# Graph neural network with SAGE, relational, attention and final SAGE layers

A Trainium2 kernel in raw Bass, and a series of changes to it. Each change is traced through the code, then its result is given.

The kernel keeps node features and a dense adjacency in SBUF and runs its layers as blocks in which each engine has its own instruction stream, ordered by semaphores. The relational layer processes the edges in 34 turns of six groups of 512 edges. For four groups of a turn, Pool gathers source rows into `got` by the indices in `idx`; for the other two, PE picks the rows with `select` matrices into `psum` banks 3 and 4, and they reach `pair_pick` through `picked_T`, except in turn 0, which gathers them. PE multiplies the rows by the one-hots in `hot`, the scalar engine copies each product to `zs`, PE applies the relation weights in `outputs`, and the vector engine adds the windows to `aggT`. Counts such as `s_z`, `s_zs`, `s_got`, `s_selmm` and `s_pT` tell each engine when a slot or bank is filled or free.

## The inputs

The reference program's inputs, by name, type and shape:

~~~text
x: float32 [3125, 64]
src: int32 [103125]
dst: int32 [103125]
edge_attr_8: float32 [103125, 8]
edge_type_16: int32 [103125]
L0_gnn_W1l: float32 [64, 64]
L0_gnn_b1l: float32 [64]
L0_gnn_W1r: float32 [64, 64]
L0_gnn_W2l: float32 [64, 64]
L0_gnn_b2l: float32 [64]
L0_gnn_W2r: float32 [64, 64]
L1_gnn_weight: float32 [16, 64, 64]
L2_gnn_W1: float32 [64, 64]
L2_gnn_a1s: float32 [64]
L2_gnn_a1d: float32 [64]
L2_gnn_b1: float32 [64]
L2_gnn_W2: float32 [64, 64]
L2_gnn_a2s: float32 [64]
L2_gnn_a2d: float32 [64]
L2_gnn_b2: float32 [64]
L2_gnn_W3: float32 [64, 64]
L2_gnn_a3s: float32 [64]
L2_gnn_a3d: float32 [64]
L2_gnn_b3: float32 [64]
L3_gnn_W_self1: float32 [64, 64]
L3_gnn_W_neigh1: float32 [64, 64]
L3_gnn_b1: float32 [64]
L3_gnn_gamma1: float32 [64]
L3_gnn_beta1: float32 [64]
L3_gnn_W_self2: float32 [64, 64]
L3_gnn_W_neigh2: float32 [64, 64]
L3_gnn_b2: float32 [64]
L3_gnn_gamma2: float32 [64]
L3_gnn_beta2: float32 [64]
~~~

## The kernel

This version passes the check below. Parts that the changes do not touch are left out, as marked.

~~~python
import concourse.bass as bass
from concourse import mybir
from contextlib import ExitStack
FP32 = mybir.dt.float32
FP16 = mybir.dt.float16
BF16 = mybir.dt.bfloat16
I32 = mybir.dt.int32
U32 = mybir.dt.uint32
ALU = mybir.AluOpType
ACT = mybir.ActivationFunctionType
AX = mybir.AxisListType
N = 3125
D = 64
E = 103125
P = 125
NT = N // P
NC = 5
TC = NT // NC
CW = N // NC
ET = 128
GT = 4
GE = ET * GT
ACT_TILES = 2
GB = -(-E // GE)
SIX = 6
G = -(-GB // SIX) * SIX
TURNS = G // SIX
assert GB % 2 == 0 and TURNS % 2 == 0
W = 20
AW = N + W + (N + W) % 2
R = 16
KEY_BASE = 1024
SELECTS = 5
OFFSETS = (0, 1, 4, 2, 3, 5)
FETCHED = {0: 0, 1: 1, 3: 2, 4: 3}
PICKED = {2: 0, 5: 1}
TAIL = 20
PAD_DST = 1 << 20
MAGIC = 12582912.0
LO_SCALE = 2048.0
LN_EPS = 1e-5
RING = TC
POOL_SLOTS = [1, 3]
MATS = ["L0_W1l", "L0_W1r", "L0_W2l", "L0_W2r", "G_W1", "G_W2", "G_W3", "S_self1", "S_neigh1", "S_self2", "S_neigh2"]
VECS = ["L0_b1", "L0_b2", "G_as1", "G_as2", "G_as3", "G_ad1", "G_ad2", "G_ad3", "G_b1", "G_b2", "G_b3",
# ... lines 46 to 54 left out
def gnn(nc, x_in, dst_groups, src_groups, src_tiles, dst_tiles, type_tiles, mats_in, vecs_in, rel_in, out):
    ctx = ExitStack()
    with ctx:
        names = set()
        def sem(name, scope=None):
            assert name not in names, name
            names.add(name)
            return (scope or ctx).enter_context(nc.semaphore(name))
        def sb(name, shape, dt, scope=None):
            return (scope or ctx).enter_context(nc.sbuf_tensor(name, shape, dt))
# ... lines 65 to 73 left out
        psum = ctx.enter_context(nc.psum_tensor("psum", [128, 8, 512], FP32))
# ... lines 75 to 91 left out
        key_table = nc.dram_tensor("key_table", [2 * 128, GE], FP16, kind="Internal").ap()
# ... lines 93 to 123 left out
        with block as block:
# ... lines 125 to 140 left out
            def _(pool):
# ... lines 142 to 151 left out
                pool.partition_all_reduce(gstat[:, 3, 1:2], gstat[:, 3, 0:1], 128,
                                          bass.bass_isa.ReduceOp.max).then_inc(s_spanall, 1)
            @block.scalar
            def _(act):
                act.memzero(adj_words[:, zero_cut:]).then_inc(s_zeroed2, 1)
                act.wait_ge(s_zeroed2, 1)
            @block.tensor
            def _(pe):
                pe.wait_ge(s_ident2, 2)
                pe.wait_ge(s_diag, 2)
                pe.matmul(psum[:, 0, 0:256], ones[:, :], diag[:, :, :], start=True, stop=True).then_inc(s_basebc, 1)
            @block.vector
            def _(dve):
# ... lines 165 to 214 left out
        with nc.Fori(0, passes):
            with nc.Block() as block:
# ... lines 217 to 262 left out
                def _(act):
# ... lines 264 to 268 left out
                    def relus(g, half):
                        act.wait_ge(s_sq, g + 1)
                        act.activation(src_hot[:, half, 0:ACT_TILES, :], square[:, half, :, :], ACT.Relu, bias=1.0,
                                       scale=-2.0).then_inc(s_src, 1)
                    def copy_window(g, half, first):
                        act.wait_ge(s_outer, g + 1)
                        if not first:
                            act.wait_ge(s_added, g - 1)
                        act.activation(window[:, half, :], psum[0:P, half, 0:W * NT], ACT.Copy).then_inc(s_window, 1)
                    one_hots(0, 0)
                    relus(0, 0)
                    one_hots(1, 1)
                    relus(1, 1)
                    def groups(i, first):
                        for half in range(2):
                            g = 2 * i + half
# ... lines 285 to 315 left out
        def layer_norm_relu(tag, h, tmp, loops=None, dmas=()):
            s_c, s_var, s_std = sem(tag + "_ln_chain"), sem(tag + "_ln_var"), sem(tag + "_ln_std")
            with nc.Block() as block:
# ... lines 319 to 321 left out
                    def _(sp):
                        for to, origin in dmas:
                            sp.dma_start(to, origin).then_inc(s_moved, 16)
                        sp.wait_ge(s_moved, 16 * len(dmas))
# ... lines 326 to 328 left out
                    def _(pool):
                        flat = adj[:, :, :].rearrange("p t n -> p (t n)")
                        for lo, hi in ((0, TAIL), (TAIL, NT)):
                            if lo == TAIL:
                                pool.wait_ge(s_reload, 16)
                            with pool.Fori(lo, hi) as t:
                                own = flat[:, bass.ds(t * (AW + P), P)]
                                pool.tensor_tensor(own, own, ident[0:P, 0:P], loops).then_inc(s_loops, 1)
                        pool.wait_ge(s_loops, NT)
                @block.vector
                def _(dve):
                    v = nc.vector
                    link = Chain(dve, s_c)
                    link(v.tensor_reduce(stat[:, 0, :], x_sb[:, :, :], AX.X, ALU.add))
                    link(v.tensor_scalar(stat[:, 0, :], stat[:, 0, :], 1.0 / D, None, ALU.mult))
                    link(v.tensor_tensor(tmp, x_sb[:, :, :], over_features(stat[:, 0, :]), ALU.subtract))
                    link(v.tensor_tensor(h, tmp, tmp, ALU.mult))
                    link(v.tensor_reduce(stat[:, 1, :], h, AX.X, ALU.add))
                    v.tensor_scalar(stat[:, 1, :], stat[:, 1, :], 1.0 / D, LN_EPS, ALU.mult, ALU.add).then_inc(s_var, 1)
                    dve.wait_ge(s_std, 1)
                    link(v.reciprocal(stat[:, 3, :], stat[:, 2, :]))
                    link(v.scalar_tensor_tensor(h, tmp, 0.0, over_features(stat[:, 3, :]), ALU.max, ALU.mult))
                @block.scalar
                def _(act):
                    act.wait_ge(s_var, 1)
                    act.activation(stat[:, 2, :], stat[:, 1, :], ACT.Sqrt).then_inc(s_std, 1)
        def sage_layer(tag, h, hT, agg, parts, scale, z, bias, w_agg, w_self, mean, after_chunk=None, column_sums=False):
            s_scaled, s_high, s_split, s_t, s_tc, s_agg, s_aggc, s_z, s_zc, s_c = (sem(f"{tag}_{n}") for n in (
                "features_scaled", "high_parts_ready", "parts_ready", "transposed", "transpose_copied", "aggregated", "aggregate_copied", "projected",
# ... lines 358 to 360 left out
            with nc.Block() as block:
                @block.vector
                def _(dve):
# ... lines 364 to 377 left out
                    for c in range(NC):
                        dve.wait_ge(s_z, c + 1)
                        zc = z[:, c * TC:(c + 1) * TC, :]
                        pa = psum[0:P, 4, 0:TC * D].rearrange("p (t d) -> p t d", d=D)
# ... lines 382 to 393 left out
                def _(act):
                    for c in range(NC):
                        tiles = slice(c * TC, (c + 1) * TC)
                        if scale is None:
                            act.activation(parts[:, tiles, 0:D], h[:, tiles, :], ACT.Copy).then_inc(s_high, 1)
                        else:
                            act.wait_ge(s_scaled, c + 1)
                            act.activation(parts[:, tiles, 0:D], z[:, tiles, :], ACT.Copy,
                                           scale=1.0 / LO_SCALE).then_inc(s_high, 1)
                    for c in range(NC):
                        act.wait_ge(s_agg, c + 1)
                        if c >= 2:
                            act.wait_ge(s_z, c - 1)
                        act.activation(agg[:, c % 2, :].rearrange("p (t q) -> p t q", q=P),
                                       blocks(c % 2)[:, 0:TC, 0:P], ACT.Copy).then_inc(s_aggc, 1)
                        act.wait_ge(s_t, c + 1)
                        act.activation(hT[:, c % 2, :].rearrange("p (t q) -> p t q", q=P),
                                       blocks(3)[0:D, 0:TC, 0:P], ACT.Copy).then_inc(s_tc, 1)
                @block.tensor
                def _(pe):
# ... lines 414 to 432 left out
                    def project(c):
# ... lines 434 to 437 left out
                        for t in range(TC):
# ... lines 439 to 441 left out
                            last = pe.matmul(psum[0:P, 5 if mean else 4, cols], hT[:, c % 2, node], w_self,
                                             start=mean, stop=True)
                        last.then_inc(s_z, 1)
                    def sums_over_nodes(c):
                        pe.wait_ge(s_zc, c + 1)
# ... lines 447 to 461 left out
        adj_saved = nc.dram_tensor("adj_saved", [P, (NT - TAIL) * AW], FP16, kind="Internal").ap()
# ... lines 463 to 465 left out
        with nc.Block() as block:
            @block.sync
            def _(sp):
                sp.dma_start(adj_saved, adj_tail).then_inc(s_spill, 16)
            @block.scalar
            def _(act):
                for name in ("L0_W1l", "L0_W2l", "S_neigh1"):
                    w = mats[D:2 * D, MATS.index(name), :]
                    act.activation(w, w, ACT.Copy, scale=1.0 / LO_SCALE).then_inc(s_wscale, 1)
                act.wait_ge(s_wscale, 3)
        with ExitStack() as scope:
# ... lines 477 to 487 left out
            sage_layer("l0a", h[:, :, :], hT, agg, parts, None, z[:, :, :], vec0("L0_b1"), mat("L0_W1l", 128),
                       mat("L0_W1r"), False, after_chunk=relu_and_squares)
            s_c, s_nrm = sem("l0_norm_chain"), sem("l0_norm")
            with nc.Block() as block:
                @block.vector
                def _(dve):
                    v = nc.vector
                    link = Chain(dve, s_c)
                    dve.wait_ge(s_nrm, 1)
                    link(v.tensor_scalar(stat[:, 1, :], stat[:, 1, :], 1e-12, None, ALU.max))
                    link(v.reciprocal(stat[:, 2, :], stat[:, 1, :]))
                    link(v.tensor_tensor(h[:, :, :], z[:, :, :], over_features(stat[:, 2, :]), ALU.mult))
                @block.scalar
                def _(act):
                    act.activation(stat[:, 1, :], stat[:, 0, :], ACT.Sqrt).then_inc(s_nrm, 1)
            sage_layer("l0b", h[:, :, :], hT, agg, parts, None, z[:, :, :], vec0("L0_b2"), mat("L0_W2l", 128),
                       mat("L0_W2r"), False)
            add_residual(nc, sem("l0_residual"), x_sb, z)
        x_saved = nc.dram_tensor("x_saved", [P, NT * D], FP32, kind="Internal").ap()
        x_flat = x_sb[:, :, :].rearrange("p t d -> p (t d)")
        h_parts = x_flat.bitcast(FP16).rearrange("p (t d) -> p t d", d=2 * D)
        table = nc.dram_tensor("h_table", [N, 2 * D], FP16, kind="Internal").ap()
        with ExitStack() as scope:
# ... lines 511 to 516 left out
            with nc.Block() as block:
                @block.vector
                def _(dve):
                    nc.vector.tensor_scalar(tmp[:, :, :], h[:, :, :], LO_SCALE, None, ALU.mult).then_inc(s_hs, 1)
                    dve.wait_ge(s_hp, 1)
                    dve.wait_ge(s_hs, 1)
                    nc.vector.scalar_tensor_tensor(h_parts[:, :, D:2 * D], h_parts[:, :, 0:D], -LO_SCALE, tmp[:, :, :],
                                                   ALU.mult, ALU.add).then_inc(s_lp, 1)
                    dve.wait_ge(s_lp, 1)
                @block.scalar
                def _(act):
                    act.activation(h_parts[:, :, 0:D], h[:, :, :], ACT.Copy).then_inc(s_hp, 1)
                @block.sync
                def _(sp):
                    sp.wait_ge(s_lp, 1)
                    sp.dma_start(rows[0:cut], h_parts[0:cut, :, :]).then_inc(s_table, 16)
                    sp.dma_start(rows[cut:P], h_parts[cut:P, :, :]).then_inc(s_table, 16)
                    sp.wait_ge(s_table, 32)
                    sp.wait_ge(s_spill, 16)
        with ExitStack() as scope:
            RW = R * W
            aggT = sb("l1_aggT", [D, AW], FP32, scope)
            rel = sb("l1_rel", [2 * D, R, D], FP32, scope)
            idx = sb("l1_idx", [128, 4 * GT], U32, scope)
            idx_first = sb("l1_idx_first", [128, 2 * GT], U32, scope)
            pair_pick = sb("l1_picked", [128, 2, GT, 2 * D], FP16, scope)
            picked_T = sb("l1_picked_T", [2 * D, 2, GE], FP16, scope)
            ident16 = sb("l1_ident16", [128, 128], FP16, scope)
            zs = sb("l1_z", [2 * D, R, SIX, W], FP32, scope)
            col_tab = sb("l1_col_tab", [128, G * GT], FP32, scope)
            free = adj_all[:, TAIL:NT, :].rearrange("p t n -> p (t n)")
            place = 0
            def carve(count):
                nonlocal place
                place += count
                assert place <= (NT - TAIL) * AW
                return free[:, place - count:place]
            select = carve(SELECTS * 2 * GE).rearrange("p (s e) -> p s e", s=SELECTS)
            key_row = carve(2 * 2 * GE)
            got = carve(4 * GT * 2 * D).rearrange("p (g t d) -> p g t d", g=4, t=GT)
            hot_space = carve(3 * GT * RW)
            hot = hot_space.bitcast(BF16).rearrange("p (s t w) -> p s t w", s=3, t=GT)
# ... lines 559 to 563 left out
            with nc.Block() as block:
                @block.sync
                def _(sp):
                    sp.dma_start(rel[0:D, :, :], rel_in).then_inc(s_rel, 16)
                    sp.dma_start(rel[D:2 * D, :, :], rel_in).then_inc(s_rel, 16)
                @block.scalar
                def _(act):
                    act.memzero(aggT[:, AW // 3:2 * (AW // 3)]).then_inc(s_az, 1)
                    act.wait_ge(s_az, 1)
                    act.wait_ge(s_rel, 32)
                    act.activation(rel[D:2 * D, :, :], rel[D:2 * D, :, :], ACT.Copy, scale=1.0 / LO_SCALE).then_inc(s_relc, 1)
                    act.wait_ge(s_relc, 1)
                @block.gpsimd
                def _(pool):
                    pool.iota(ri, pattern=[[1, RW]], base=0, channel_multiplier=0).then_inc(s_iw, 1)
                    pool.memset(aggT[:, 2 * (AW // 3):], 0.0).then_inc(s_pz, 1)
                    pool.wait_ge(s_pz, 1)
                @block.vector
                def _(dve):
                    v = nc.vector
                    link = Chain(dve, s_ic)
                    link(v.memset(aggT[:, 0:AW // 3], 0.0))
                    link(v.memset(pass_off[:, :], 0.0))
                    link(v.tensor_copy(ident16[:, :], ident[:, :]))
                    dve.wait_ge(s_iw, 1)
                    link(v.tensor_copy(rf[:, :], ri))
            s_gc, s_ix0, s_ix, s_tick, s_hot, s_asq, s_ahot, s_z, s_zs, s_sum, s_added, s_sel, s_selmm, s_picked, s_pT, s_turned = (
                sem("l1_" + n, scope) for n in (
                    "pass_chain", "first_indices", "indices_ready", "wait_carrier", "hot_ready", "first_squares", "first_hot_ready",
                    "z_in_psum", "z_copied", "summed", "window_added", "select_ready", "select_used", "picked_copied",
                    "picked_T_copied", "picked_turned"))
            s_got = [sem(f"l1_gathered{k}", scope) for k in range(4)]
            s_first = [sem(f"l1_first_rows{k}", scope) for k in range(2)]
            s_key = sem("l1_keys_in", scope)
            ENG = mybir.EngineType
            LAST = TURNS - 1
            def static(j, value):
                return isinstance(j, int) and j == value
            with nc.Fori(0, passes):
                with nc.Block() as block:
                    @block.sync
                    def _(sp):
                        def keys(j, half):
                            rows = key_table[bass.ds(SIX * j + SIX + 4, 2), :].rearrange("(o g) e -> o (g e)", o=1)
                            sp.dma_start(key_row[0:P, half * 2 * GE:(half + 1) * 2 * GE], rows.to_broadcast([P, 2 * GE]))\
                                .then_inc(s_key, 16)
                        keys(0, 0)
                        sp.wait_ge(s_key, 16)
                        keys(1, 1)
                        with sp.Fori(1, TURNS // 2 - 1) as q:
                            for half in range(2):
                                sp.wait_ge(s_sel, NT * (2 * q - 1 + half) + 1)
                                keys(2 * q + half, half)
                        sp.wait_ge(s_sel, NT * (TURNS - 3) + 1)
                        keys(TURNS - 2, 0)
                    @block.gpsimd
                    def _(pool):
                        def gather(to, index, done):
                            for t in range(GT):
                                pool.indirect_dma_start(
                                    out=to[:, t, :], out_offset=None, in_=table[:, :],
                                    in_offset=bass.IndirectOffsetOnAxis(ap=index[:, t:t + 1], axis=0),
                                ).then_inc(done, 16)
                        def fetch(j):
                            for half in range(2):
                                pool.wait_ge(s_ix, 2 * j + half - 1)
                                pool.sem_inc(s_tick, 1)
                                for k in (2 * half, 2 * half + 1):
                                    gather(got[:, k, :, :], idx[:, k * GT:(k + 1) * GT], s_got[k])
                        pool.tensor_copy(idx[:, :], src_tab[:, 0:4 * GT]).then_inc(s_ix0, 1)
                        pool.tensor_copy(idx_first[:, :], src_tab[:, 4 * GT:6 * GT]).then_inc(s_ix0, 1)
                        pool.wait_ge(s_ix0, 2)
                        pool.sem_inc(s_tick, 1)
                        for k in range(2):
                            gather(got[:, k, :, :], idx[:, k * GT:(k + 1) * GT], s_got[k])
                        gather(pair_pick[:, 0, :, :], idx_first[:, 0:GT], s_first[0])
                        for k in range(2, 4):
                            gather(got[:, k, :, :], idx[:, k * GT:(k + 1) * GT], s_got[k])
                        gather(pair_pick[:, 1, :, :], idx_first[:, GT:2 * GT], s_first[1])
                        with nc.Fori(1, TURNS, engines=[ENG.Pool], head_slot={ENG.Pool: 0}) as j:
                            fetch(j)
                    @block.scalar
                    def _(act):
                        def square(j, pos):
                            slot = pos % 3
                            act.activation(hot[:, slot, 0, :], rf[:, :], ACT.Square, scale=-1.0,
                                           bias=col_tab[:, bass.ds(j * (SIX * GT) + OFFSETS[pos] * GT, 1)]).then_inc(s_asq, 1)
                        def relu(j, pos):
                            slot = pos % 3
                            act.wait_ge(s_asq, SIX * j + pos + 1)
                            act.activation(hot[:, slot, 0, :], hot[:, slot, 0, :], ACT.Relu, scale=-2.0, bias=1.0)\
                               .then_inc(s_ahot, 1)
                        def indices(j, half):
                            cols = slice(half * 2 * GT, (half + 1) * 2 * GT)
                            act.activation(idx[:, cols], src_tab[:, bass.ds((j + 1) * (SIX * GT) + half * 2 * GT, 2 * GT)],
                                           ACT.Copy).then_inc(s_ix, 1)
                        def picked_T_out(j):
                            act.wait_ge(s_selmm, NT * j)
                            for k in range(2):
                                act.activation(picked_T[:, k, :], psum[:, 3 + k, :], ACT.Copy).then_inc(s_pT, 1)
                        def picked_out(j):
                            for k in range(2):
                                act.wait_ge(s_turned, 2 * (j - 1) + k + 1)
                                act.activation(pair_pick[:, k, :, :].rearrange("p t d -> p (t d)"),
                                               psum[:, 5 + k, :], ACT.Copy).then_inc(s_picked, 1)
                        def z_out(j, pos):
                            act.wait_ge(s_z, SIX * j + pos + 1)
                            if pos == 0 and not static(j, 0):
                                act.wait_ge(s_sum, j)
                            act.activation(zs[:, :, pos, :], psum[:, pos % 2, 0:RW].rearrange("p (r w) -> p r w", w=W),
                                           ACT.Copy).then_inc(s_zs, 1)
                        def turn(j):
                            for pos in range(SIX):
                                if pos == 0 and not static(j, 0):
                                    picked_T_out(j)
                                if pos == 1 and not static(j, 0):
                                    picked_out(j)
                                later = (j, pos + 2) if pos + 2 < SIX else (j + 1, pos + 2 - SIX)
                                if not (static(j, LAST) and pos + 2 >= SIX):
                                    square(*later)
                                z_out(j, pos)
                                if pos in (1, 4) and not static(j, LAST):
                                    indices(j, 0 if pos == 1 else 1)
                                if not (static(j, LAST) and pos + 2 >= SIX):
                                    relu(*later)
                        act.wait_ge(s_gc, 7)
                        for pos in range(2):
                            square(0, pos)
                            relu(0, pos)
                        turn(0)
                        with nc.Fori(1, LAST, engines=[ENG.Activation], head_slot={ENG.Activation: 0}) as j:
                            turn(j)
                        turn(LAST)
                    @block.tensor
                    def _(pe):
                        def z(j, pos):
                            n = SIX * j + pos
                            slot, bank = pos % 3, pos % 2
                            pe.wait_ge(s_hot, n + 1)
                            pe.wait_ge(s_ahot, n + 1)
                            if pos in FETCHED:
                                pe.wait_ge(s_got[FETCHED[pos]], 16 * GT * (j + 1))
                                rows = got[:, FETCHED[pos], :, :]
                            else:
                                if static(j, 0):
                                    pe.wait_ge(s_first[PICKED[pos]], 16 * GT)
                                else:
                                    pe.wait_ge(s_picked, 2 * (j - 1) + PICKED[pos] + 1)
                                rows = pair_pick[:, PICKED[pos], :, :]
                            if not (static(j, 0) and pos < 2):
                                pe.wait_ge(s_zs, n - 1)
                            for t in range(GT):
                                last = pe.matmul(psum[:, bank, 0:RW], rows[:, t, :], hot[:, slot, t, :],
                                                 start=(t == 0), stop=(t == GT - 1))
                            last.then_inc(s_z, 1)
                        def outputs(j):
                            pe.wait_ge(s_zs, SIX * j + SIX)
                            if not static(j, 0):
                                pe.wait_ge(s_added, SIX * j)
                            for r in range(R):
                                last = pe.matmul(psum[0:D, 2, 0:SIX * W], rel[:, r, :],
                                                 zs[:, r, :, :].rearrange("p a w -> p (a w)"), start=(r == 0),
                                                 stop=(r == R - 1))
                            last.then_inc(s_sum, 1)
                        def pick(j, lo, hi):
                            for k in range(lo, hi):
                                if k % 2 == 0:
                                    pe.wait_ge(s_sel, NT * j + min(k + 2, NT))
                                for t in range(2):
                                    last = pe.matmul(psum[:, 3 + t, :], h_parts[:, k, :],
                                                     select[0:P, k % SELECTS, t * GE:(t + 1) * GE],
                                                     start=(k == 0), stop=(k == NT - 1), skip_group_check=True)
                                last.then_inc(s_selmm, 1)
                        def turned(j):
                            for k in range(2):
                                pe.wait_ge(s_pT, 2 * (j - 1) + k + 1)
                                for t in range(GT):
                                    edge = slice(t * ET, (t + 1) * ET)
                                    last = pe.matmul(psum[:, 5 + k, edge], picked_T[:, k, edge], ident16[:, :],
                                                     start=True, stop=True)
                                last.then_inc(s_turned, 1)
                        def turn(j):
                            for pos, lo, hi in ((0, 0, 4), (1, 4, 8), (2, 8, 12), (3, 12, 18), (4, 18, 22), (5, 22, NT)):
                                z(j, pos)
                                if pos == 0 and not static(j, 0):
                                    turned(j)
                                if not static(j, LAST):
                                    pick(j, lo, hi)
                            outputs(j)
                        turn(0)
                        with nc.Fori(1, LAST, engines=[ENG.PE], head_slot={ENG.PE: 0}) as j:
                            turn(j)
                        turn(LAST)
                    @block.vector
                    def _(dve):
                        v = nc.vector
                        link = Chain(dve, s_gc)
                        def hots(j, pos):
                            n = SIX * j + pos
                            if not (isinstance(j, int) and n < 3):
                                dve.wait_ge(s_z, n - 2)
                            for t in range(1, GT):
                                last = v.tensor_scalar(hot[:, pos % 3, t, :], rf[:, :],
                                                       col_tab[:, bass.ds(j * (SIX * GT) + OFFSETS[pos] * GT + t, 1)],
                                                       None, ALU.is_equal)
                            last.then_inc(s_hot, 1)
                        def selects(j, lo, hi):
                            if static(j, LAST):
                                return
                            for k in range(lo, hi):
                                if k % 2 == 0 and not (static(j, 0) and k < 4):
                                    dve.wait_ge(s_selmm, NT * j + min(k + 2, NT) - SELECTS)
                                keys = key_row[0:P, bass.ds((j % 2) * (2 * GE), 2 * GE)]
                                v.tensor_scalar(select[0:P, k % SELECTS, :], keys, node_key[:, k:k + 1],
                                                None, ALU.is_equal).then_inc(s_sel, 1)
                        def base_of(j, pos):
                            return dve.value_load(base_row[0:1, bass.ds(SIX * j + OFFSETS[pos], 1)], min_val=0, max_val=N)
                        def add_window(j, pos, base):
                            if pos == 0:
                                dve.wait_ge(s_sum, j + 1)
                            if not static(SIX * j + pos, 0):
                                dve.wait_ge(s_added, SIX * j + pos)
                            win = aggT[:, bass.ds(base, W)]
                            v.tensor_tensor(win, win, psum[0:D, 2, pos * W:(pos + 1) * W], ALU.add).then_inc(s_added, 1)
                        def turn(j):
                            if not static(j, LAST):
                                dve.wait_ge(s_key, 16 * (j + 1))
                            selects(j, 0, 4)
                            hots(j, 1)
                            selects(j, 4, 8)
                            hots(j, 2)
                            for pos in range(SIX):
                                if not static(j, 0):
                                    base = base_of(j - 1, pos)
                                selects(j, 8 + pos, 9 + pos)
                                if not static(j, 0):
                                    add_window(j - 1, pos, base)
                                if pos == 3:
                                    hots(j, 3)
                            selects(j, 14, 18)
                            hots(j, 4)
                            selects(j, 18, 22)
                            hots(j, 5)
                            selects(j, 22, NT)
                            if not static(j, LAST):
                                hots(j + 1, 0)
                        link(v.tensor_scalar(base_row[:, :], basef_row[:, :], pass_off[0:1, 0:1], float(N), ALU.add, ALU.min))
# ... lines 811 to 816 left out
                        hots(0, 0)
                        turn(0)
                        with nc.Fori(1, LAST, engines=[ENG.DVE], head_slot={ENG.DVE: 0}) as j:
                            turn(j)
                        turn(LAST)
                        for pos in range(SIX):
                            add_window(LAST, pos, base_of(LAST, pos))
                        link(v.tensor_scalar(pass_off[:, :], pass_off[:, :], float(W), None, ALU.add))
                        dve.wait_ge(s_added, G)
                nc.all_engine_barrier()
                nc.gpsimd.dma_reset()
                nc.all_engine_barrier()
                for s in (s_gc, s_ix0, s_ix, s_tick, s_hot, s_asq, s_ahot, s_z, s_zs, s_sum, s_added, s_sel, s_selmm, s_picked,
                          s_pT, s_turned, *s_got, *s_first, s_key):
                    nc.sync.sem_clear(s)
# ... lines 832 to 835 left out
                def _(sp):
                    sp.dma_start(x_flat, x_saved).then_inc(s_xb, 16)
                    sp.dma_start(adj_tail, adj_saved).then_inc(s_reload, 16)
                @block.tensor
                def _(pe):
                    for c in range(NC):
                        if c >= 2:
                            pe.wait_ge(s_x, c - 1)
                        for t in range(TC):
                            node = c * CW + t * P
                            last = pe.transpose(psum[0:P, c % 2, t * D:(t + 1) * D], aggT[:, node:node + P], ident[0:D, 0:D])
                        last.then_inc(s_t, 1)
                @block.vector
                def _(dve):
                    dve.wait_ge(s_xb, 16)
                    for c in range(NC):
                        dve.wait_ge(s_t, c + 1)
                        tiles = slice(c * TC, (c + 1) * TC)
                        part = psum[0:P, c % 2, 0:TC * D].rearrange("p (t d) -> p t d", d=D)
                        nc.vector.tensor_tensor(x_sb[:, tiles, :], x_sb[:, tiles, :], part, ALU.add).then_inc(s_x, 1)
                    dve.wait_ge(s_x, NC)
        edge_scope.close()
        vecs = sb("vecs", [P, len(VECS) - 2, D], FP32)
        with ExitStack() as scope:
# ... lines 860 to 864 left out
            row_table = nc.dram_tensor("row_table", [NC, 2 * CW], FP32, kind="Internal").ap()
# ... lines 866 to 892 left out
                def _(sp):
                    sp.dma_start(x_flat, x_saved).then_inc(s_back, 16)
                    sp.wait_ge(s_back, 16)
            add_residual(nc, sem("l2_residual"), x_sb, o_all, D)
        with ExitStack() as scope:
# ... lines 898 to 904 left out
            bound_col = sb("l3_bound_col", [128, 2], FP32, scope)
            def batch_norm_lrelu(tag, gamma, beta, scale_next=False):
                s_c, s_sq, s_sumsq, s_var, s_std = (sem(f"{tag}_{n}") for n in (
                    "bn_chain", "bn_squares", "bn_sum_squares", "bn_var", "bn_std"))
# ... lines 909 to 912 left out
                    def _(pe):
                        for t in range(NT):
                            if t % TC == 0:
                                pe.wait_ge(s_sq, t // TC + 1)
                            last = pe.matmul(psum[0:P, 1, 0:D], ones[0:P, 0:P], h[:, t, :], start=(t == 0), stop=(t == NT - 1))
                        last.then_inc(s_sumsq, 1)
                        if scale_next:
                            pe.wait_ge(s_c, 5 + 5)
                            pe.transpose(psum[:, 0, 0:P], bound[:, :, :].rearrange("p k d -> p (k d)"), ident[0:P, 0:P])\
                                .then_inc(s_col, 1)
                    @block.scalar
                    def _(act):
                        act.wait_ge(s_var, 1)
                        act.activation(bn[:, 2, :], bn[:, 1, :], ACT.Sqrt).then_inc(s_std, 1)
# ... lines 927 to 971 left out
def gat_layer(nc, sem, b):
# ... lines 973 to 982 left out
    with nc.Block() as block:
# ... lines 984 to 1003 left out
        def _(act):
            for c in range(NC):
                act.wait_ge(s_t, c + 1)
                if c >= 2:
                    act.wait_ge(s_h, c - 1)
                act.activation(tiled(hT[:, c % 2, :]), blocks(2 * (c % 2))[0:D, 0:TC, 0:P], ACT.Copy).then_inc(s_tc, 1)
        @block.gpsimd
        def _(pool):
            pool.wait_ge(s_ext, 1)
            pool.partition_all_reduce(ext[0:P, 2:4], ext[0:P, 0:2], P, bass.bass_isa.ReduceOp.max).then_inc(s_ext2, 1)
        @block.vector
        def _(dve):
# ... lines 1016 to 1041 left out
    def max_step(dve, k, out, dst):
        if isinstance(k, int) and k == 0:
            return nc.vector.tensor_scalar(out, adj[:, 0, dst], a_unit[:, 0:1], None, ALU.min)
        return nc.vector.scalar_tensor_tensor(out, adj[:, bass.ds(k, 1), dst].rearrange("p a q -> p (a q)"),
                                              a_unit[:, bass.ds(k, 1)], out, ALU.min, ALU.max)
    def shifts(link, first, count):
        tiles = slice(first * TC, (first + count) * TC)
        m, log, ad = m_max[:, tiles], m_log[:, tiles], a_d[:, tiles]
# ... lines 1050 to 1057 left out
    with nc.Block() as block:
# ... lines 1059 to 1085 left out
        def _(pool):
            if b["layer"] == 0:
                pool.memset(b["ones16"][:, :], 1.0).then_inc(s_one, 1)
            pool.tensor_tensor(b["tmp"], hx[:, :, 0:D], b["over_tiles"](b["a_dst"]), ALU.mult).then_inc(s_ad, 1)
# ... lines 1090 to 1115 left out
        def _(act):
            act.wait_ge(s_rt, 1)
            act.activation(rT, psum[0:4 * TC, 6, 0:P], ACT.Copy).then_inc(s_rtc, 1)
        @block.sync
        def _(sp):
            sp.wait_ge(s_rtc, 1)
            sp.dma_start(row_table[0:2, :].rearrange("c (k q) -> (c k) q", q=P), rT).then_inc(s_table, 16)
            sp.wait_ge(s_table, 16)
# ... lines 1124 to 1130 left out
    LAG = 2
    def pool_slots(c):
        return list(range(RING)) if c + 2 < NC else [1, 3]
    def dve_slots(c):
        return [s for s in range(RING) if s not in pool_slots(c)]
    def turn(slots, c, i, s):
        return sum(len(slots(a)) for a in range(c)) * (NT // RING) + i * len(slots(c)) + slots(c).index(s) + 1
    with nc.Block() as block:
        @block.sync
        def _(sp):
            for c in range(NC):
                if c >= 2:
                    sp.wait_ge(s_nrc, c - 1)
                    sp.dma_start(row_table[c:c + 1, :].rearrange("c (k q) -> (c k) q", q=P), rT[0:2 * TC, :]).then_inc(s_nst, 16)
                    sp.wait_ge(s_nst, 16 * (c - 1))
                    sp.wait_ge(s_pre, (c - 1) * NT)
                sp.dma_start(rrow[:, c % 2, :, :].rearrange("p k q -> p (k q)"), row_table[c:c + 1, :].to_broadcast([P, 2 * CW]))\
                    .then_inc(s_rows[c % 2], 16)
        @block.vector
        def _(dve):
# ... lines 1151 to 1165 left out
            def next_max(c, k):
# ... lines 1167 to 1172 left out
                half = c % 2
                max_step(dve, k, mx[:, half * CW:(half + 1) * CW], slice((c + 2) * CW, (c + 3) * CW)).then_inc(s_next, 1)
            def turns(c, lo, hi):
                with dve.Fori(lo, hi) as i:
                    for s in range(RING):
# ... lines 1178 to 1203 left out
        def _(pool):
            for c in range(NC):
                def mask(k, s):
                    pool.wait_ge(s_exp, c * NT + k + 1)
                    pool.tensor_tensor(ring[:, s, :], ring[:, s, :], adj[:, bass.ds(k, 1), c * CW:(c + 1) * CW]
                                       .rearrange("p a q -> p (a q)"), ALU.mult).then_inc(s_wp, 1)
                with pool.Fori(0, NT // RING) as i:
                    for s in pool_slots(c):
                        mask(i * RING + s, s)
        @block.scalar
        def _(act):
            def exp(c, i, s):
                k = i * RING + s
                act.wait_ge(s_pre, c * NT + k + 1)
                if s in pool_slots(c):
                    act.activation(ring[:, s, :], ring[:, s, :], ACT.Relu, scale=-1.0,
                                   bias=neg_a_s[:, bass.ds(k, 1)]).then_inc(s_bound, 1)
                    act.wait_ge(s_bound, turn(pool_slots, c, i, s))
                    act.activation(ring[:, s, :], ring[:, s, :], ACT.Exp, scale=-1.0).then_inc(s_exp, 1)
                else:
                    act.activation(ring[:, s, :], ring[:, s, :], ACT.Exp, bias=a_s[:, bass.ds(k, 1)]).then_inc(s_exp, 1)
            def sums_out(c):
                act.wait_ge(s_mm, (c + 1) * NT)
                act.activation(tiled(oT[:, :]), blocks(2 * (c % 2))[0:D + 1, 0:TC, 0:P], ACT.Copy).then_inc(s_oT, 1)
            def sums_in(c):
                act.wait_ge(s_ot, c + 1)
                act.activation(o_all[:, c * TC:(c + 1) * TC, :],
                               psum[0:P, 6, 0:TC * (D + 1)].rearrange("p (t d) -> p t d", d=D + 1), ACT.Copy).then_inc(s_oc, 1)
            def turns(c, lo, hi):
                with act.Fori(lo, hi) as i:
                    for s in range(RING):
                        exp(c, i, s)
            for c in range(NC):
# ... lines 1237 to 1245 left out
                if 2 <= c + 1 < NC:
                    act.wait_ge(s_nrt, c)
                    if c > 1:
                        act.wait_ge(s_nst, 16 * (c - 1))
                    act.activation(rT[0:2 * TC, :], psum[0:2 * TC, 7, 0:P], ACT.Copy).then_inc(s_nrc, 1)
                for s in range(RING):
                    exp(c, 4, s)
# ... lines 1253 to 1255 left out
        def _(pe):
            def product(c, k):
                i, s = divmod(k, RING)
                if s in pool_slots(c):
                    pe.wait_ge(s_wp, turn(pool_slots, c, i, s))
                else:
                    pe.wait_ge(s_w, turn(dve_slots, c, i, s))
                o = blocks(2 * (c % 2))
                for out_part, weights in ((o[0:D + 1, 0:4, 0:P], tiled(ring[:, s, 0:4 * P])),
# ... lines 1265 to 1298 left out
        def _(dve):
            v = nc.vector
            link = Chain(dve, s_n)
            link(v.tensor_scalar(m_max, o_all[:, :, D], 1e-16, None, ALU.add))
            link(v.reciprocal(m_log, m_max))
            link(v.tensor_tensor(h_in, h_in, b["over_features"](m_log), ALU.mult))
            link(v.tensor_tensor(h_in, h_in, b["over_tiles"](b["bias"]), ALU.add))
            if b["relu"]:
                link(v.tensor_scalar(h_in, h_in, 0.0, None, ALU.max))
# ... lines 1308 to 1310 left out
        def _(dve):
            nc.vector.tensor_tensor(x_sb[:, :, :], x_sb[:, :, :], z[:, :, 0:width], ALU.add).then_inc(s_res, 1)
            dve.wait_ge(s_res, 1)
# ... lines 1314 to 1317 left out
        def _(sp):
            sp.dma_start(out, x_sb[:, :, :]).then_inc(s_out, 16)
            sp.wait_ge(s_out, 16)
def kernel(**inputs):
# ... lines 1322 to 1352 left out
    args = [nc.dram_tensor(k, v.shape, mybir.dt.from_np(v.dtype), kind="ExternalInput").ap() for k, v in arrays.items()]
    out = nc.dram_tensor("out", (P, NT, D), FP32, kind="ExternalOutput").ap()
# ... lines 1355 to 1358 left out
~~~

## The check

Each version is built for the chip and then run in the instruction-level simulator with its race detector on. The run must end, and the outputs must be finite and agree with the reference within bounds. A version can fail by a data race (a PSUM bank conflict among them), a semaphore race, a deadlock, NaN or inf, wrong values, a read of memory that it has not written, or a refusal by the build. The simulator fills memory that was never written with NaN and refuses most reads of bytes that still belong to an earlier tile.

## Change 1, to the kernel above

~~~diff
--- before.py
+++ after.py
@@ -537,7 +537,7 @@
             RW = R * W
             aggT = sb("l1_aggT", [D, AW], FP32, scope)
             rel = sb("l1_rel", [2 * D, R, D], FP32, scope)
-            idx = sb("l1_idx", [128, 4 * GT], U32, scope)
+            idx = sb("l1_idx", [128, 2, 4 * GT], U32, scope)
             idx_first = sb("l1_idx_first", [128, 2 * GT], U32, scope)
             pair_pick = sb("l1_picked", [128, 2, GT, 2 * D], FP16, scope)
             picked_T = sb("l1_picked_T", [2 * D, 2, GE], FP16, scope)
@@ -597,6 +597,7 @@
             s_key = sem("l1_keys_in", scope)
             ENG = mybir.EngineType
             LAST = TURNS - 1
+            FREED = {k: pos + 1 for pos, k in FETCHED.items()}
             def static(j, value):
                 return isinstance(j, int) and j == value
             with nc.Fori(0, passes):
@@ -624,24 +625,27 @@
                                     out=to[:, t, :], out_offset=None, in_=table[:, :],
                                     in_offset=bass.IndirectOffsetOnAxis(ap=index[:, t:t + 1], axis=0),
                                 ).then_inc(done, 16)
-                        def fetch(j):
-                            for half in range(2):
-                                pool.wait_ge(s_ix, 2 * j + half - 1)
+                        def fetch(j, half):
+                            pool.wait_ge(s_ix, j)
+                            for k in range(4):
+                                pool.wait_ge(s_z, SIX * (j - 1) + FREED[k])
                                 pool.sem_inc(s_tick, 1)
-                                for k in (2 * half, 2 * half + 1):
-                                    gather(got[:, k, :, :], idx[:, k * GT:(k + 1) * GT], s_got[k])
-                        pool.tensor_copy(idx[:, :], src_tab[:, 0:4 * GT]).then_inc(s_ix0, 1)
+                                gather(got[:, k, :, :], idx[:, half, k * GT:(k + 1) * GT], s_got[k])
+                        pool.tensor_copy(idx[:, 0, :], src_tab[:, 0:4 * GT]).then_inc(s_ix0, 1)
                         pool.tensor_copy(idx_first[:, :], src_tab[:, 4 * GT:6 * GT]).then_inc(s_ix0, 1)
+                        pool.tensor_copy(idx[:, 1, :], src_tab[:, SIX * GT:(SIX + 4) * GT]).then_inc(s_ix, 1)
                         pool.wait_ge(s_ix0, 2)
                         pool.sem_inc(s_tick, 1)
                         for k in range(2):
-                            gather(got[:, k, :, :], idx[:, k * GT:(k + 1) * GT], s_got[k])
+                            gather(got[:, k, :, :], idx[:, 0, k * GT:(k + 1) * GT], s_got[k])
                         gather(pair_pick[:, 0, :, :], idx_first[:, 0:GT], s_first[0])
                         for k in range(2, 4):
-                            gather(got[:, k, :, :], idx[:, k * GT:(k + 1) * GT], s_got[k])
+                            gather(got[:, k, :, :], idx[:, 0, k * GT:(k + 1) * GT], s_got[k])
                         gather(pair_pick[:, 1, :, :], idx_first[:, GT:2 * GT], s_first[1])
-                        with nc.Fori(1, TURNS, engines=[ENG.Pool], head_slot={ENG.Pool: 0}) as j:
-                            fetch(j)
+                        with nc.Fori(0, TURNS // 2 - 1, engines=[ENG.Pool], head_slot={ENG.Pool: 0}) as q:
+                            fetch(2 * q + 1, 1)
+                            fetch(2 * q + 2, 0)
+                        fetch(LAST, 1)
                     @block.scalar
                     def _(act):
                         def square(j, pos):
@@ -653,10 +657,10 @@
                             act.wait_ge(s_asq, SIX * j + pos + 1)
                             act.activation(hot[:, slot, 0, :], hot[:, slot, 0, :], ACT.Relu, scale=-2.0, bias=1.0)\
                                .then_inc(s_ahot, 1)
-                        def indices(j, half):
-                            cols = slice(half * 2 * GT, (half + 1) * 2 * GT)
-                            act.activation(idx[:, cols], src_tab[:, bass.ds((j + 1) * (SIX * GT) + half * 2 * GT, 2 * GT)],
-                                           ACT.Copy).then_inc(s_ix, 1)
+                        idx_flat = idx[:, :, :].rearrange("p h c -> p (h c)")
+                        def indices(j):
+                            act.activation(idx_flat[:, bass.ds((j % 2) * (4 * GT), 4 * GT)],
+                                           src_tab[:, bass.ds((j + 2) * (SIX * GT), 4 * GT)], ACT.Copy).then_inc(s_ix, 1)
                         def picked_T_out(j):
                             act.wait_ge(s_selmm, NT * j)
                             for k in range(2):
@@ -672,7 +676,7 @@
                                 act.wait_ge(s_sum, j)
                             act.activation(zs[:, :, pos, :], psum[:, pos % 2, 0:RW].rearrange("p (r w) -> p r w", w=W),
                                            ACT.Copy).then_inc(s_zs, 1)
-                        def turn(j):
+                        def turn(j, indexed):
                             for pos in range(SIX):
                                 if pos == 0 and not static(j, 0):
                                     picked_T_out(j)
@@ -682,18 +686,19 @@
                                 if not (static(j, LAST) and pos + 2 >= SIX):
                                     square(*later)
                                 z_out(j, pos)
-                                if pos in (1, 4) and not static(j, LAST):
-                                    indices(j, 0 if pos == 1 else 1)
+                                if pos == 4 and indexed:
+                                    indices(j)
                                 if not (static(j, LAST) and pos + 2 >= SIX):
                                     relu(*later)
                         act.wait_ge(s_gc, 7)
                         for pos in range(2):
                             square(0, pos)
                             relu(0, pos)
-                        turn(0)
-                        with nc.Fori(1, LAST, engines=[ENG.Activation], head_slot={ENG.Activation: 0}) as j:
-                            turn(j)
-                        turn(LAST)
+                        turn(0, True)
+                        with nc.Fori(1, LAST - 1, engines=[ENG.Activation], head_slot={ENG.Activation: 0}) as j:
+                            turn(j, True)
+                        turn(LAST - 1, False)
+                        turn(LAST, False)
                     @block.tensor
                     def _(pe):
                         def z(j, pos):
~~~

The change gives `idx` two slots by turn parity, has `indices` fill a slot two turns ahead, and lets each `got` gather in `fetch` wait on `s_z`. Two things are to be checked: whether the `s_ix` increments from the Pool engine's copy into `idx[:, 1, :]` and from `indices` are ordered, and whether `indices(j)` overwrites its slot only after the gathers of turn `j` have read it.

`s_ix` has two producers. Pool's third starting copy, into `idx[:, 1, :]`, adds one, and `indices(j)` on the scalar engine adds one in each of the turns 0 to 31. Pool then waits for `s_ix0` at 2, which counts only the first two copies. No wait ahead of the starting gathers covers the third copy, so the starting gathers do not prove the third copy complete.

`indices(0)` follows `z_out(0, 4)`, which needs `s_z` at 5. Of the gathers, `z(0, 0)` to `z(0, 4)` need the starting ones and nothing from `fetch(2 * q + 1, 1)`. Neither increment is ordered against the other, so `pool.wait_ge(s_ix, j)` at j = 1 can be met by `indices(0)`, which wrote slot 0.

For the overwrite, `z(j, 0)`, `z(j, 1)`, `z(j, 3)` and `z(j, 4)` wait for `s_got[0]` to `s_got[3]` at 64 * (j + 1), and `indices(j)` runs after them, so turn j's gathers have read the slot. That place holds; the count of 1 does not show that slot 1 is written, and the semaphore races.

Verdict: it fails with a semaphore race.

Result: the version failed with a semaphore race.

~~~text
SemaphoreRace: Activation (I-2089) increments semaphore 172:l1_indices_ready from 1 to 2 and is not ordered after Pool (I-14968)'s wait for it >= 1, which can be met by Pool (I-1777) (incremented it to 1) and also by this update: on hardware the wait may pass after either.
~~~

## Change 2, to the kernel above

~~~diff
--- before.py
+++ after.py
@@ -537,7 +537,7 @@
             RW = R * W
             aggT = sb("l1_aggT", [D, AW], FP32, scope)
             rel = sb("l1_rel", [2 * D, R, D], FP32, scope)
-            idx = sb("l1_idx", [128, 4 * GT], U32, scope)
+            idx = sb("l1_idx", [128, 2, 4 * GT], U32, scope)
             idx_first = sb("l1_idx_first", [128, 2 * GT], U32, scope)
             pair_pick = sb("l1_picked", [128, 2, GT, 2 * D], FP16, scope)
             picked_T = sb("l1_picked_T", [2 * D, 2, GE], FP16, scope)
@@ -597,6 +597,7 @@
             s_key = sem("l1_keys_in", scope)
             ENG = mybir.EngineType
             LAST = TURNS - 1
+            FREED = {k: pos + 1 for pos, k in FETCHED.items()}
             def static(j, value):
                 return isinstance(j, int) and j == value
             with nc.Fori(0, passes):
@@ -624,24 +625,27 @@
                                     out=to[:, t, :], out_offset=None, in_=table[:, :],
                                     in_offset=bass.IndirectOffsetOnAxis(ap=index[:, t:t + 1], axis=0),
                                 ).then_inc(done, 16)
-                        def fetch(j):
-                            for half in range(2):
-                                pool.wait_ge(s_ix, 2 * j + half - 1)
+                        def fetch(j, half):
+                            pool.wait_ge(s_ix, j)
+                            for k in range(4):
+                                pool.wait_ge(s_z, SIX * (j - 1) + FREED[k])
                                 pool.sem_inc(s_tick, 1)
-                                for k in (2 * half, 2 * half + 1):
-                                    gather(got[:, k, :, :], idx[:, k * GT:(k + 1) * GT], s_got[k])
-                        pool.tensor_copy(idx[:, :], src_tab[:, 0:4 * GT]).then_inc(s_ix0, 1)
+                                gather(got[:, k, :, :], idx[:, half, k * GT:(k + 1) * GT], s_got[k])
+                        pool.tensor_copy(idx[:, 0, :], src_tab[:, 0:4 * GT]).then_inc(s_ix0, 1)
                         pool.tensor_copy(idx_first[:, :], src_tab[:, 4 * GT:6 * GT]).then_inc(s_ix0, 1)
+                        pool.tensor_copy(idx[:, 1, :], src_tab[:, SIX * GT:(SIX + 4) * GT]).then_inc(s_ix, 1)
                         pool.wait_ge(s_ix0, 2)
                         pool.sem_inc(s_tick, 1)
                         for k in range(2):
-                            gather(got[:, k, :, :], idx[:, k * GT:(k + 1) * GT], s_got[k])
+                            gather(got[:, k, :, :], idx[:, 0, k * GT:(k + 1) * GT], s_got[k])
                         gather(pair_pick[:, 0, :, :], idx_first[:, 0:GT], s_first[0])
                         for k in range(2, 4):
-                            gather(got[:, k, :, :], idx[:, k * GT:(k + 1) * GT], s_got[k])
+                            gather(got[:, k, :, :], idx[:, 0, k * GT:(k + 1) * GT], s_got[k])
                         gather(pair_pick[:, 1, :, :], idx_first[:, GT:2 * GT], s_first[1])
-                        with nc.Fori(1, TURNS, engines=[ENG.Pool], head_slot={ENG.Pool: 0}) as j:
-                            fetch(j)
+                        fetch(1, 1)
+                        with nc.Fori(1, TURNS // 2, engines=[ENG.Pool], head_slot={ENG.Pool: 0}) as q:
+                            fetch(2 * q, 0)
+                            fetch(2 * q + 1, 1)
                     @block.scalar
                     def _(act):
                         def square(j, pos):
@@ -653,10 +657,10 @@
                             act.wait_ge(s_asq, SIX * j + pos + 1)
                             act.activation(hot[:, slot, 0, :], hot[:, slot, 0, :], ACT.Relu, scale=-2.0, bias=1.0)\
                                .then_inc(s_ahot, 1)
-                        def indices(j, half):
-                            cols = slice(half * 2 * GT, (half + 1) * 2 * GT)
-                            act.activation(idx[:, cols], src_tab[:, bass.ds((j + 1) * (SIX * GT) + half * 2 * GT, 2 * GT)],
-                                           ACT.Copy).then_inc(s_ix, 1)
+                        idx_flat = idx[:, :, :].rearrange("p h c -> p (h c)")
+                        def indices(j):
+                            act.activation(idx_flat[:, bass.ds((j % 2) * (4 * GT), 4 * GT)],
+                                           src_tab[:, bass.ds((j + 2) * (SIX * GT), 4 * GT)], ACT.Copy).then_inc(s_ix, 1)
                         def picked_T_out(j):
                             act.wait_ge(s_selmm, NT * j)
                             for k in range(2):
@@ -672,7 +676,7 @@
                                 act.wait_ge(s_sum, j)
                             act.activation(zs[:, :, pos, :], psum[:, pos % 2, 0:RW].rearrange("p (r w) -> p r w", w=W),
                                            ACT.Copy).then_inc(s_zs, 1)
-                        def turn(j):
+                        def turn(j, indexed):
                             for pos in range(SIX):
                                 if pos == 0 and not static(j, 0):
                                     picked_T_out(j)
@@ -682,18 +686,19 @@
                                 if not (static(j, LAST) and pos + 2 >= SIX):
                                     square(*later)
                                 z_out(j, pos)
-                                if pos in (1, 4) and not static(j, LAST):
-                                    indices(j, 0 if pos == 1 else 1)
+                                if pos == 4 and indexed:
+                                    indices(j)
                                 if not (static(j, LAST) and pos + 2 >= SIX):
                                     relu(*later)
                         act.wait_ge(s_gc, 7)
                         for pos in range(2):
                             square(0, pos)
                             relu(0, pos)
-                        turn(0)
-                        with nc.Fori(1, LAST, engines=[ENG.Activation], head_slot={ENG.Activation: 0}) as j:
-                            turn(j)
-                        turn(LAST)
+                        turn(0, True)
+                        with nc.Fori(1, LAST - 1, engines=[ENG.Activation], head_slot={ENG.Activation: 0}) as j:
+                            turn(j, True)
+                        turn(LAST - 1, False)
+                        turn(LAST, False)
                     @block.tensor
                     def _(pe):
                         def z(j, pos):
~~~

The change splits `idx` into two parity slots filled two turns ahead, gates each gather in `fetch` on `s_z`, and issues `fetch(1, 1)` before the Pool loop. Two things are to be checked: whether each `got[:, k]` is refilled only after the last matmul of the previous turn that reads it, and whether `s_ix`, incremented by both Pool and `indices`, takes its increments in a fixed order.

`FREED` is {0: 1, 1: 2, 2: 4, 3: 5}. In turn j - 1, `got[:, k]` is read by `z(j - 1, pos)` with `FETCHED[pos]` equal to k, and the last of its four matmuls brings `s_z` to 6 * (j - 1) + pos + 1. Matmuls complete in program order. `pool.wait_ge(s_z, SIX * (j - 1) + FREED[k])` names exactly that count before the gather into `got[:, k, :, :]`, so the refill is ordered behind its readers.

On `s_ix`, the copy into `idx[:, 1, :]` adds one on Pool, and `indices(0)` adds one on the scalar engine. `pool.wait_ge(s_ix0, 2)` counts the two copies before it, not this one. `indices(0)` comes after `z_out(0, 4)`, which needs `s_z` at 5, and the matmuls behind that count use the gathers issued ahead of `fetch(1, 1)`.

Nothing makes `indices(0)` wait for Pool's copy or for Pool's wait. `fetch(1, 1)` waits for `s_ix` at 1, and either increment can supply it. If `indices(0)` does, only slot 0 is known to be refilled while the gathers read slot 1, so the increments race.

Verdict: it fails with a semaphore race.

Result: the version failed with a semaphore race.

~~~text
SemaphoreRace: Activation (I-2089) increments semaphore 172:l1_indices_ready from 1 to 2 and is not ordered after Pool (I-1854)'s wait for it >= 1, which can be met by Pool (I-1777) (incremented it to 1) and also by this update: on hardware the wait may pass after either.
~~~

## Change 3, to the kernel above

~~~diff
--- before.py
+++ after.py
@@ -537,7 +537,7 @@
             RW = R * W
             aggT = sb("l1_aggT", [D, AW], FP32, scope)
             rel = sb("l1_rel", [2 * D, R, D], FP32, scope)
-            idx = sb("l1_idx", [128, 4 * GT], U32, scope)
+            idx = sb("l1_idx", [128, 2, 4 * GT], U32, scope)
             idx_first = sb("l1_idx_first", [128, 2 * GT], U32, scope)
             pair_pick = sb("l1_picked", [128, 2, GT, 2 * D], FP16, scope)
             picked_T = sb("l1_picked_T", [2 * D, 2, GE], FP16, scope)
@@ -597,6 +597,7 @@
             s_key = sem("l1_keys_in", scope)
             ENG = mybir.EngineType
             LAST = TURNS - 1
+            FREED = {k: pos + 1 for pos, k in FETCHED.items()}
             def static(j, value):
                 return isinstance(j, int) and j == value
             with nc.Fori(0, passes):
@@ -624,24 +625,28 @@
                                     out=to[:, t, :], out_offset=None, in_=table[:, :],
                                     in_offset=bass.IndirectOffsetOnAxis(ap=index[:, t:t + 1], axis=0),
                                 ).then_inc(done, 16)
-                        def fetch(j):
-                            for half in range(2):
-                                pool.wait_ge(s_ix, 2 * j + half - 1)
+                        def fetch(j, half):
+                            if not static(j, 1):
+                                pool.wait_ge(s_ix, j - 1)
+                            for k in range(4):
+                                pool.wait_ge(s_z, SIX * (j - 1) + FREED[k])
                                 pool.sem_inc(s_tick, 1)
-                                for k in (2 * half, 2 * half + 1):
-                                    gather(got[:, k, :, :], idx[:, k * GT:(k + 1) * GT], s_got[k])
-                        pool.tensor_copy(idx[:, :], src_tab[:, 0:4 * GT]).then_inc(s_ix0, 1)
+                                gather(got[:, k, :, :], idx[:, half, k * GT:(k + 1) * GT], s_got[k])
+                        pool.tensor_copy(idx[:, 0, :], src_tab[:, 0:4 * GT]).then_inc(s_ix0, 1)
                         pool.tensor_copy(idx_first[:, :], src_tab[:, 4 * GT:6 * GT]).then_inc(s_ix0, 1)
-                        pool.wait_ge(s_ix0, 2)
+                        pool.tensor_copy(idx[:, 1, :], src_tab[:, SIX * GT:(SIX + 4) * GT]).then_inc(s_ix0, 1)
+                        pool.wait_ge(s_ix0, 3)
                         pool.sem_inc(s_tick, 1)
                         for k in range(2):
-                            gather(got[:, k, :, :], idx[:, k * GT:(k + 1) * GT], s_got[k])
+                            gather(got[:, k, :, :], idx[:, 0, k * GT:(k + 1) * GT], s_got[k])
                         gather(pair_pick[:, 0, :, :], idx_first[:, 0:GT], s_first[0])
                         for k in range(2, 4):
-                            gather(got[:, k, :, :], idx[:, k * GT:(k + 1) * GT], s_got[k])
+                            gather(got[:, k, :, :], idx[:, 0, k * GT:(k + 1) * GT], s_got[k])
                         gather(pair_pick[:, 1, :, :], idx_first[:, GT:2 * GT], s_first[1])
-                        with nc.Fori(1, TURNS, engines=[ENG.Pool], head_slot={ENG.Pool: 0}) as j:
-                            fetch(j)
+                        fetch(1, 1)
+                        with nc.Fori(1, TURNS // 2, engines=[ENG.Pool], head_slot={ENG.Pool: 0}) as q:
+                            fetch(2 * q, 0)
+                            fetch(2 * q + 1, 1)
                     @block.scalar
                     def _(act):
                         def square(j, pos):
@@ -653,10 +658,10 @@
                             act.wait_ge(s_asq, SIX * j + pos + 1)
                             act.activation(hot[:, slot, 0, :], hot[:, slot, 0, :], ACT.Relu, scale=-2.0, bias=1.0)\
                                .then_inc(s_ahot, 1)
-                        def indices(j, half):
-                            cols = slice(half * 2 * GT, (half + 1) * 2 * GT)
-                            act.activation(idx[:, cols], src_tab[:, bass.ds((j + 1) * (SIX * GT) + half * 2 * GT, 2 * GT)],
-                                           ACT.Copy).then_inc(s_ix, 1)
+                        idx_flat = idx[:, :, :].rearrange("p h c -> p (h c)")
+                        def indices(j):
+                            act.activation(idx_flat[:, bass.ds((j % 2) * (4 * GT), 4 * GT)],
+                                           src_tab[:, bass.ds((j + 2) * (SIX * GT), 4 * GT)], ACT.Copy).then_inc(s_ix, 1)
                         def picked_T_out(j):
                             act.wait_ge(s_selmm, NT * j)
                             for k in range(2):
@@ -672,7 +677,7 @@
                                 act.wait_ge(s_sum, j)
                             act.activation(zs[:, :, pos, :], psum[:, pos % 2, 0:RW].rearrange("p (r w) -> p r w", w=W),
                                            ACT.Copy).then_inc(s_zs, 1)
-                        def turn(j):
+                        def turn(j, indexed):
                             for pos in range(SIX):
                                 if pos == 0 and not static(j, 0):
                                     picked_T_out(j)
@@ -682,18 +687,19 @@
                                 if not (static(j, LAST) and pos + 2 >= SIX):
                                     square(*later)
                                 z_out(j, pos)
-                                if pos in (1, 4) and not static(j, LAST):
-                                    indices(j, 0 if pos == 1 else 1)
+                                if pos == 4 and indexed:
+                                    indices(j)
                                 if not (static(j, LAST) and pos + 2 >= SIX):
                                     relu(*later)
                         act.wait_ge(s_gc, 7)
                         for pos in range(2):
                             square(0, pos)
                             relu(0, pos)
-                        turn(0)
-                        with nc.Fori(1, LAST, engines=[ENG.Activation], head_slot={ENG.Activation: 0}) as j:
-                            turn(j)
-                        turn(LAST)
+                        turn(0, True)
+                        with nc.Fori(1, LAST - 1, engines=[ENG.Activation], head_slot={ENG.Activation: 0}) as j:
+                            turn(j, True)
+                        turn(LAST - 1, False)
+                        turn(LAST, False)
                     @block.tensor
                     def _(pe):
                         def z(j, pos):
~~~

The change splits `idx` into two parity slots, counts Pool's three starting copies on `s_ix0`, and leaves `s_ix` to `indices`, which runs two turns ahead. Two things are to be checked: whether `s_ix >= j - 1` in `fetch(j, half)` means that turn `j`'s indices are in slot `half`, and whether `indices(j)` writes its slot only after turn `j`'s gathers have read it.

Only `indices` increments `s_ix`. `turn(0, True)` and the loop over j = 1 to 31 call it 32 times, and `indices(i)` brings the count to i + 1. It writes slot i % 2 from column (i + 2) * 24 of `src_tab`. The wait for j - 1 therefore means that `indices(j - 2)` has finished: slot j % 2, columns from j * 24. Even turns pass `half` 0 and odd turns 1, which match, and turn 33 asks for 32, the final count. Turn 1 skips the wait, and its slot 1 was filled from column 24 by the third copy, which `pool.wait_ge(s_ix0, 3)` covers.

`indices(j)` stands after `z_out(j, 4)`, which waits for `s_z` at 6 * j + 5. The matmuls behind that count waited for each `s_got[k]` at 64 * (j + 1), four gathers of 16 per turn. Turn j + 1's gathers on a given `s_got[k]` start only after the matmuls that waited for it, so they cannot fill the count. By the Trainium skill ("DMA: Bandwidth & Descriptors") a full count means that the data has landed, so the gathers of turn j have used their indices before the slot is overwritten.

Verdict: it passes the check.

Result: the version passed the check.

## Change 4, on top of change 3

~~~diff
--- before.py
+++ after.py
@@ -643,10 +643,10 @@
                         for k in range(2, 4):
                             gather(got[:, k, :, :], idx[:, 0, k * GT:(k + 1) * GT], s_got[k])
                         gather(pair_pick[:, 1, :, :], idx_first[:, GT:2 * GT], s_first[1])
-                        fetch(1, 1)
-                        with nc.Fori(1, TURNS // 2, engines=[ENG.Pool], head_slot={ENG.Pool: 0}) as q:
-                            fetch(2 * q, 0)
+                        with nc.Fori(0, TURNS // 2 - 1, engines=[ENG.Pool], head_slot={ENG.Pool: 0}) as q:
                             fetch(2 * q + 1, 1)
+                            fetch(2 * q + 2, 0)
+                        fetch(LAST, 1)
                     @block.scalar
                     def _(act):
                         def square(j, pos):
~~~

The change moves `fetch(1, 1)` into the Pool loop, which now pairs an odd turn with the following even one, and issues `fetch(LAST, 1)` after it. Two things are to be checked: whether the loop and tail fetch every turn from 1 to `LAST` once from its own `idx` slot, and whether the wait on `s_ix` at `q = 0` is satisfied without any increment from `indices`.

`TURNS` is 34, so `nc.Fori(0, TURNS // 2 - 1, ...)` runs q = 0 to 15. `fetch(2 * q + 1, 1)` covers the odd turns 1 to 31, and `fetch(2 * q + 2, 0)` the even turns 2 to 32. `fetch(LAST, 1)` adds turn 33. Each of the 33 turns appears once and in ascending order. `indices` fills slot j % 2, so odd turns read slot 1 and even turns slot 0, as the calls say.

Inside the loop j is not a Python integer, so `static(j, 1)` is false and `pool.wait_ge(s_ix, j - 1)` is emitted for turn 1 too. At q = 0 its value is 2 * 0 + 1 - 1 = 0, which a semaphore at zero meets; `nc.sync.sem_clear(s)` returns `s_ix` to zero after each pass. No call of `indices` is needed for it. Turn 1's data in slot 1 comes from Pool's third copy, and `pool.wait_ge(s_ix0, 3)` stands ahead of the loop in the same stream. Turn 2 then needs a count of 1, given by `indices(0)` after `z(0, 4)`; the rows of `z(0, 0)` to `z(0, 4)` come from the starting gathers. The tail needs 32, the number of `indices` calls.

Verdict: it passes the check.

Result: the version passed the check.
